# A change to a kernel

A Trainium2 kernel in Tile. Each change is traced through the code before it is run; then its result is given, and at the end why.

## The inputs

From the reference program:

~~~python
kernel_name = 'mk_gnn_resnorm_d2_gnn_r8_10e588'
~~~

The reference program's inputs, by name, type and shape:

~~~text
x: float32 [2500, 256]
src: int32 [82500]
dst: int32 [82500]
edge_type_8: int32 [82500]
edge_weight1: float32 [82500, 1]
L0_gnn_basis: float32 [2, 8, 256, 256]
L0_gnn_coeff: float32 [2, 8, 8]
L0_gnn_bias: float32 [2, 256]
L1_gnn_W_in: float32 [256, 256]
L1_gnn_b_in: float32 [256]
L1_gnn_W_agg: float32 [3, 256, 256]
L1_gnn_W_self: float32 [3, 256, 256]
L1_gnn_b_hid: float32 [3, 256]
L1_gnn_W_out: float32 [256, 256]
L1_gnn_b_out: float32 [256]
~~~

## The kernel

This version passes the check below. Parts that the changes do not touch are left out, as marked.

~~~python
import math
from contextlib import ExitStack
import numpy as np
import concourse.bass as bass
import concourse.tile as tile
from concourse import mybir
from concourse._compat import with_exitstack
F32 = mybir.dt.float32
F16 = mybir.dt.float16
F8 = mybir.dt.float8e4
U8 = mybir.dt.uint8
I32 = mybir.dt.int32
AF = mybir.ActivationFunctionType
OP = mybir.AluOpType
AX = mybir.AxisListType
PSUM = bass.MemoryType.PSUM
DRAM = bass.MemoryType.DRAM
P = 128
N = 2500
E = 82500
D = 256
R = 8
B = 8
EPS = 1e-5
NCH = -(-E // P)
LAST = E - (NCH - 1) * P
NT = -(-N // P)
TRI = [(0, 7), (2, 12), (5, 16)]
QUI = [(0, 7), (2, 12), (5, 16), (9, 20), (12, 25)]
TW, QW = 16, 25
NTRI, NQUI = NCH // 3, NCH // 5
# ... lines 32 to 37 stand in the diff
SC = 32.0
SW = 256.0
# ... lines 40 to 56 stand in the diff
def group_tiles():
    mean = E / N
    def dev(e):
        t = e / E
        return MARGIN * math.sqrt((E - N) * t * (1 - t)) + 40
    lo, hi = [], []
    for g in range(NG):
        e0, e1 = g * GT * 3 * P, min((g + 1) * GT * 3 * P, E) - 1
        lo.append(max(0, math.floor((e0 - dev(e0)) / mean) - 1) // P)
        hi.append((min(N, math.ceil((e1 + dev(e1)) / mean) + 2) - 1) // P)
    return lo, hi
TLO, THI = group_tiles()
NB = len(TRI) + len(QUI) + 1
NF = 2 * NT + 2 * NB + 3
def shape_constants():
    g = np.arange(NCH) // (GT * 3)
    crow = np.stack([np.array(TLO)[g] * P, np.array(THI)[g] * P])
    p = np.arange(P)
    ccol = np.concatenate([(p % TW)[:, None], (p[:, None] % 16 == np.arange(16)[None, :])], 1)
    cmax = np.array([b for _, b in TRI] + [b for _, b in QUI] + [P])
    cmin = np.array([a for a, _ in TRI] + [a for a, _ in QUI] + [0])
# ... lines 78 to 80 left out
class Steps:
    def __init__(self):
        self.work = {}
        self.now = -1
    def at(self, step, fn, *args):
        assert step > self.now
        self.work.setdefault(step, []).append((fn, args))
    def soon(self, steps, fn, *args):
        self.work.setdefault(self.now + steps, []).insert(0, (fn, args))
    def run_until(self, step):
        while self.now < step:
            self.now += 1
            for fn, args in self.work.pop(self.now, ()):
                fn(*args)
def layernorm(nc, pool, y, n, eps):
# ... lines 96 to 102 left out
    nc.vector.tensor_scalar(y[:n], y[:n], mv[:n, 0:1], sd[:n], op0=OP.subtract, op1=OP.mult)
def general(ctx, tc, x, srcT, dstT, etT, nrmT, basis, coeff, bias, w_in, b_in, w_agg, w_self, b_hid,
            w_out, b_out, out, x_d, h_d, x1_d):
    nc = tc.nc
    one = ctx.enter_context(tc.tile_pool(name="g_one", bufs=1))
    two = ctx.enter_context(tc.tile_pool(name="g_two", bufs=2))
    ps_s = ctx.enter_context(tc.tile_pool(name="g_ps_s", bufs=1, space=PSUM))
    ps_o = ctx.enter_context(tc.tile_pool(name="g_ps_o", bufs=1, space=PSUM))
    H = NT // 2
    iota = one.tile([P, H * P], F32, name="g_iota")
    nc.gpsimd.iota(iota, pattern=[[1, H * P]], base=0, channel_multiplier=0,
                   allow_small_or_imprecise_dtypes=True)
    iop = one.tile([P, 1], F32, name="g_iop")
    nc.gpsimd.iota(iop, pattern=[[0, 1]], base=0, channel_multiplier=1,
                   allow_small_or_imprecise_dtypes=True)
    ident = one.tile([P, P], F32, name="g_ident")
    nc.vector.tensor_scalar(ident, iota[:, :P], iop, None, op0=OP.is_equal)
# ... lines 120 to 131 left out
    nrm = one.tile([P, NCH], F32, name="g_nrm")
    nc.sync.dma_start(nrm, nrmT)
# ... lines 134 to 138 left out
    nc.vector.tensor_scalar(srcr, src, float(R), None, op0=OP.mult)
    nc.vector.tensor_add(rel, srcr, rel)
    W0 = one.tile([P, 2, 2, R, D], F32, name="g_W0")
    cb = one.tile([P, B, 2, R], F32, name="g_cb")
    for b in range(B):
        nc.sync.dma_start(cb[:, b], bcast_rows(coeff[16 * b], 2 * R).rearrange("p (l r) -> p l r", l=2))
    for l in range(2):
        for h in range(2):
            for b in range(B):
                bs = two.tile([P, D], F32, name="g_bs")
                nc.sync.dma_start(bs, basis[l, b, h * P:(h + 1) * P])
                for r in range(R):
                    if b == 0:
                        nc.vector.tensor_scalar(W0[:, l, h, r], bs, cb[:, b, l, r:r + 1], None, op0=OP.mult)
                    else:
                        nc.vector.scalar_tensor_tensor(W0[:, l, h, r], bs, cb[:, b, l, r:r + 1], W0[:, l, h, r],
                                                       op0=OP.mult, op1=OP.add)
# ... lines 156 to 163 left out
    deg = one.tile([P, NT], F32, name="g_deg")
# ... lines 165 to 171 left out
    def segment_sum(table, ix, seg, weights, finish):
        for half in range(2):
            acc = ps_s.tile([P, H // 2, 2 * D], F32, name="g_acc")
            for k in range(H // 2):
                nc.tensor.matmul(acc[:, k], zero[:, :P], zero, start=True, stop=False, skip_group_check=True)
            def chunk(c, n):
                m = two.tile([P, 3], F32, name="g_m")
                nc.vector.tensor_scalar(m[:n, 0:1], seg[:n, c], -float(half * H * P), None, op0=OP.add)
                if weights:
                    nc.vector.tensor_copy(m[:n, 1:2], nrm[:n, c])
# ... lines 182 to 191 left out
                S = two.tile([P, H, P], F32, name="g_S")
                nc.vector.tensor_scalar(S[:n].rearrange("p a b -> p (a b)"), iota[:n], m[:n, 0:1], m[:n, 1:2],
                                        op0=OP.is_equal, op1=OP.mult)
                for k in range(H):
                    nc.tensor.matmul(acc[:, k // 2, (k % 2) * D:(k % 2 + 1) * D], S[:n, k], v[:n],
# ... lines 197 to 199 left out
            chunk(slice(NCH - 1, NCH), LAST)
            for k in range(H):
                finish(half * H + k, acc[:, k // 2, (k % 2) * D:(k % 2 + 1) * D])
    def project(h):
        for t in range(NT):
# ... lines 205 to 208 left out
            xr = two.tile([P, R, D], F32, name="g_xr")
            for r in range(0, R, 2):
                po = ps_o.tile([P, 2, D], F32, name="g_po")
                for q in range(2):
                    for f in range(2):
                        nc.tensor.matmul(po[:n, q], yT[:, f, :n], W0[:, layer, f, r + q], start=(f == 0), stop=(f == 1))
# ... lines 215 to 225 left out
    def end_rel(t, acc):
        n = rows_of(t)
        y = two.tile([P, D], F32, name="g_y")
        nc.vector.tensor_add(y[:n], acc[:n], bb[:n, layer])
        if layer == 0:
# ... lines 231 to 240 left out
    for layer in range(2):
        project(h_d[0] if layer else x)
        segment_sum(x_d.rearrange("n r o -> (n r) o"), rel, dst, True, end_rel)
    def end_degree(t, acc):
        nc.vector.tensor_scalar(deg[:, t:t + 1], acc[:, 0:1], 1.0, None, op0=OP.max)
    segment_sum(None, None, srcf, False, end_degree)
    nc.vector.reciprocal(deg, deg)
    def end_mean(t, acc):
        n = rows_of(t)
        y = two.tile([P, D], F32, name="g_y")
        nc.vector.tensor_scalar(y[:n], acc[:n], deg[:n, t:t + 1], None, op0=OP.mult)
        aT = transposed(y, n)
        xt = two.tile([P, D], F32, name="g_xt")
        nc.sync.dma_start(xt[:n], h_d[(layer + 1) % 2][t * P:t * P + n])
        hT = transposed(xt, n)
        z = product([(aT, 1 + 2 * layer), (hT, 2 + 2 * layer)], n, 3 + layer)
        nc.scalar.activation(z[:n], z[:n], AF.Relu)
        if layer < 2:
            nc.sync.dma_start(h_d[layer % 2][t * P:t * P + n], z[:n])
# ... lines 260 to 266 left out
    for layer in range(3):
        segment_sum(h_d[(layer + 1) % 2], dst_i, srcf, False, end_mean)
@with_exitstack
def gnn_kernel(ctx, tc, x, srcT, dstT, etT, nrmT, dst3, dst5, dst5q, dstk, srcr, crow, ccol, cbnd,
               basis, coeff, bias, w_in, b_in, w_agg, w_self, b_hid, w_out, b_out, out):
    nc = tc.nc
    ctx.enter_context(tc.manual_schedule())
    dram = ctx.enter_context(tc.tile_pool(name="dram", bufs=1, space=DRAM))
    wr_d = dram.tile([2, 2, R, D, D], F16, name="wr_d")
    h1_d = dram.tile([N, D], F32, name="h1_d")
    x1_d = dram.tile([N, D], F32, name="x1_d")
    h2_d = dram.tile([N, D], F32, name="h2_d")
    xr_d = dram.tile([N, R, D], F32, name="xr_d")
# ... lines 280 to 282 left out
    xs_d = dram.tile([N, 2 * D], F16, name="xs_d")
    fl = ctx.enter_context(tc.tile_pool(name="fl", bufs=1, side="right"))
    ok = fl.tile([P, NF], F32, name="ok")
    bad = fl.tile([P, 1], I32, name="bad")
    with ExitStack() as fast:
        fast_path(fast, tc, x, srcT, dstT, etT, nrmT, dst3, dst5, dst5q, dstk, srcr, crow, ccol, cbnd,
                  basis, coeff, bias, w_in, b_in, w_agg, w_self, b_hid, w_out, b_out, out,
                  wr_d, h1_d, x1_d, part_d, self_d, ideg_d, xs_d, ok)
    with tc.tile_pool(name="end", bufs=1) as end, tc.tile_pool(name="ps_end", bufs=1, space=PSUM) as ps_end:
        one = end.tile([P, P], F32, name="one")
        nc.vector.memset(one, 1.0)
        s = end.tile([P, 1], F32, name="s")
# ... lines 295 to 297 left out
        nc.vector.tensor_scalar(bad, ps, float(2 * N + P * (2 * NB + 2) + E), None, op0=OP.not_equal)
    v = nc.values_load(bad[0:1, 0:1], min_val=0, max_val=1)
    with tc.If(v > 0):
        with ExitStack() as gctx:
            general(gctx, tc, x, srcT, dstT, etT, nrmT, basis, coeff, bias, w_in, b_in, w_agg, w_self, b_hid,
                    w_out, b_out, out, xr_d, [h1_d, h2_d], x1_d)
def fast_path(ctx, tc, x, srcT, dstT, etT, nrmT, dst3, dst5, dst5q, dstk, srcr, crow, ccol, cbnd,
              basis, coeff, bias, w_in, b_in, w_agg, w_self, b_hid, w_out, b_out, out,
              wr_d, h1_d, x1_d, part_d, self_d, ideg_d, xs_d, ok):
    nc = tc.nc
    keep = ctx.enter_context(tc.tile_pool(name="keep", bufs=1, side="right"))
    AT = keep.tile([P, NT, NPAD], F8, name="AT")
    ATu = AT.bitcast(U8)
    ATi = AT.bitcast(I32)
    both = [keep.tile([P, NT, 2, D], F16, name="both%d" % k) for k in range(2)]
    ATz = AT.rearrange("p a b -> p (a b)").bitcast(F32)
    const = ctx.enter_context(tc.tile_pool(name="const", bufs=1))
    l0 = ctx.enter_context(ExitStack())
    edge = l0.enter_context(tc.tile_pool(name="edge", bufs=1))
    idx = edge.tile([P, NCH], I32, name="idx")
    HEAD = 48
    nc.sync.dma_start(idx[:, :HEAD], srcT[:, :HEAD])
    ident = const.tile([P, P], F32, name="ident")
    iota = const.tile([P, P], F32, name="iota")
# ... lines 322 to 327 stand in the diff
    nodes = const.tile([P, NT], F32, name="nodes")
    nc.gpsimd.iota(nodes, pattern=[[P, NT]], base=-(N // 2), channel_multiplier=1,
                   allow_small_or_imprecise_dtypes=True)
    minus = const.tile([P, NT], F32, name="minus")
    one_c = const.tile([P, 1], F32, name="one_c")
    ccs = const.tile([P, 17], F32, name="ccs")
    eps = const.tile([P, 1], F32, name="eps")
    ones = const.tile([P, P], F16, name="ones")
    id16 = const.tile([P, P], F16, name="id16")
    sws = const.tile([2, P], F16, name="sws")
# ... lines 338 to 344 stand in the diff
    ps_t = l0.enter_context(tc.tile_pool(name="ps_t", bufs=1, space=PSUM))
    ps_acc = l0.enter_context(tc.tile_pool(name="ps_acc", bufs=2, space=PSUM))
# ... lines 347 to 373 stand in the diff
            return
        n = P if c < NCH - 1 else LAST
        g = gpool.tile([P, D], F32, name="g")
        if mode(layer, c) == 1:
            g = g.bitcast(F16)
            table = xs_d
        nc.gpsimd.indirect_dma_start(
            out=g[:n], out_offset=None, in_=table,
            in_offset=bass.IndirectOffsetOnAxis(ap=idx[:n, c:c + 1], axis=0))
        gathered[layer, c] = g
    for c in range(GA):
        gather(0, c, x)
    steps = Steps()
    S1 = NCH + GAP
    prep_ctx = ExitStack()
    prep = prep_ctx.enter_context(tc.tile_pool(name="prep", bufs=1))
    ti = prep.tile([P, NCH], I32, name="ti")
    tj = prep.tile([P, NCH], I32, name="tj")
    tb = prep.tile([P, NCH], I32, name="tb")
    rel3 = prep.tile([P, NCH], F32, name="rel3")
    def keys(c0, c1):
        s = slice(c0, c1)
        nc.sync.dma_start(ti[:, s], dstT[:, s])
        nc.sync.dma_start(tb[:, s], bcast_rows(dst3[c0:c1], c1 - c0))
        nc.sync.dma_start(tj[:, s], etT[:, s])
        nc.sync.dma_start(nrm[:, s], nrmT[:, s])
        if c0:
            nc.sync.dma_start(idx[:, s], srcT[:, s])
    def keys_1(c0, c1):
# ... lines 403 to 412 stand in the diff
        nc.vector.tensor_copy(hi, nrm)
        nc.vector.tensor_sub(nrml, nrm, hi)
    keys(0, HEAD)
    nc.sync.dma_start(ccs, ccol)
# ... lines 417 to 422 stand in the diff
    nc.vector.memset(sws, SW)
    nc.vector.memset(ok, 0.0)
    cf = prep.tile([P, 2, R], F32, name="cf")
    nc.scalar.dma_start(cf.rearrange("p l r -> p (l r)"), coeff)
    mix = prep.tile([P, 2, R, 16], F32, name="mix")
    nc.vector.tensor_mul(mix, cf[:, :, :, None].to_broadcast([P, 2, R, 16]),
                         ccs[:, None, None, 1:17].to_broadcast([P, 2, R, 16]))
    stage = both[1][:, 8:].rearrange("p t q d -> p (t q d)")
    def w_load(l, q):
        bs = stage[:, q % 4 * 4 * D:(q % 4 + 1) * 4 * D].bitcast(F32).rearrange("p (k o) -> p k o", k=2)
        nc.sync.dma_start(bs, basis[l].rearrange("b (i k) o -> (b i) k o", k=16)[:, 2 * q:2 * q + 2])
        return bs
    def w_mix(l, q, bs, pool, name):
        wo = stage[:, (16 + q % 2 * 4) * D:(20 + q % 2 * 4) * D].rearrange("p (q k o) -> p q k o", q=2, k=2)
        pw = pool.tile([P, 2, D], F32, name=name)
        nc.tensor.matmul(pw, mix[:, l].rearrange("p r i -> p (r i)"), bs, start=True, stop=True)
        steps.at(steps.now + (1 if l == 0 else 3), lambda: nc.scalar.mul(wo[:, 0], pw, SW))
        def low():
            nc.vector.scalar_tensor_tensor(wo[:, 1], pw, SW, wo[:, 0], op0=OP.mult, op1=OP.subtract)
            nc.sync.dma_start(wr_d[l].rearrange("t r (i k) o -> (r i) t k o", k=16)[:, :, 2 * q:2 * q + 2], wo)
        steps.at(steps.now + (2 if l == 0 else 5), low)
# ... lines 444 to 449 left out
    def w_first(q):
# ... lines 451 to 453 left out
        if q == 7:
            steps.at(steps.now + 3, load_w, 0)
    for q in range(8):
        steps.at(3 + 2 * q, w_first, q)
    tk = prep.tile([P, NG], I32, name="tk")
    br = both[1][0:1, 2:5].rearrange("p t q d -> p (t q d)").bitcast(F32).rearrange("p (k d) -> p k d", k=3)
    bp = both[1][0:1, 5:8].rearrange("p t q d -> p (t q d)").rearrange("p (q k d) -> p q k d", q=2, k=3)
    def biases():
        nc.vector.tensor_scalar(bp[:, 0], br, SC, None, op0=OP.mult)
        nc.vector.scalar_tensor_tensor(bp[:, 1], br, SC, bp[:, 0], op0=OP.mult, op1=OP.subtract)
        for q in range(2):
            nc.sync.dma_start(b2[q:q + 1], bp[:, q])
    def keys_2():
        keys_1(HEAD, NCH)
    def keys_3():
        nc.sync.dma_start(tk, dstk)
        nc.sync.dma_start(tb, bcast_rows(dst5, NCH))
        nc.sync.dma_start(bq, dst5q)
        nc.sync.dma_start(br[:, :2], bias[None])
# ... lines 473 to 485 stand in the diff
        nc.sync.dma_start(tb if row is dst3 else tb.bitcast(F32), bcast_rows(row, NCH))
    def check(k, m, k_max=None, k_min=None):
        for j in range(m):
            v = rel3[:, j:NCH:m]
            if k_max is not False:
                nc.vector.tensor_reduce(bmx[:, k + j:k + j + 1], v, axis=AX.X, op=OP.max)
            if k_min is not False:
                nc.vector.tensor_reduce(bmn[:, k + j:k + j + 1], v, axis=AX.X, op=OP.min)
    def checks(k):
        if k == 0:
            check(3, 5)
            check_row(dst3)
        elif k == 1:
            nc.vector.tensor_sub(rel3, ti, tb)
            check(0, 3)
            check_row(crow[0])
        elif k == 2:
            nc.vector.tensor_sub(rel3, ti, tb.bitcast(F32))
            check(8, 1, k_max=False)
            check_row(crow[1])
        elif k == 3:
            nc.vector.tensor_sub(rel3, ti, tb.bitcast(F32))
# ... lines 508 to 510 left out
            nc.vector.tensor_tensor(ok[:, 2 * NT:2 * NT + NB], bmn, bnd[:, :NB], op=OP.is_ge)
            nc.vector.tensor_tensor(ok[:, 2 * NT + NB:2 * NT + 2 * NB], bmx, bnd[:, NB:], op=OP.is_lt)
    NZ = NT * NPAD // 4
    ZA = 16
    def zero(k):
        n = NZ // ZA
        nc.scalar.memzero(ATz[:, k * n:(k + 1) * n])
    for k in range(ZA):
        steps.at(1 + 2 * k, zero, k)
    steps.at(4, keys_2)
    steps.at(8, keys_3)
    steps.at(12, parts_of_norms)
    steps.at(12, biases)
    steps.at(20, keys_4)
    w2 = []
    for q in range(8):
        t = 24 * (q // 2 + 4) + 17 + q % 2 * 6
        steps.at(t - 6, lambda q=q: w2.append(w_load(1, q)))
        steps.at(t, lambda q=q: w_mix(1, q, w2[q], ps_t, "pt"))
    for k in range(4):
# ... lines 531 to 552 stand in the diff
        s = ATu[:, :, bass.ds(v, QW)]
        nc.vector.tensor_add(s, s, pbs.pop(q))
    def count_at(c):
        late = c - (NCH - LAGA - 2)
        return c + LAGA if late < 0 else NCH + 20 + late // 2
    for c in range(NCH):
# ... lines 559 to 565 stand in the diff
        n = rows_of(t)
        xs = build.tile([P, D], F32, name="xs", bufs=4)
        nc.sync.dma_start(xs[:n], x[t * P:t * P + n])
        steps.at(steps.now + 3, lambda: nc.scalar.mul(both[0][:n, t, 0], xs[:n], SC))
        def low():
            nc.vector.scalar_tensor_tensor(both[0][:n, t, 1], xs[:n], SC, both[0][:n, t, 0],
                                           op0=OP.mult, op1=OP.subtract)
            nc.sync.dma_start(xs_d[t * P:t * P + n], both[0][:n, t].rearrange("p q d -> p (q d)"))
        steps.at(steps.now + 4, low)
    for t in range(NT):
        steps.at(20 + 2 * t, split_x, t)
    def weighted(layer, c, rows):
        n = P if c < NCH - 1 else LAST
        gathered[layer, c] = g = cpool.tile([P, 2 * D], F16, name="cv")
        nc.scalar.mul(g[:n, :D], rows[:n], nrm[:n, c:c + 1])
        steps.at(steps.now + 1, lambda: nc.vector.scalar_tensor_tensor(
            g[:n, D:], rows[:n], nrm[:n, c:c + 1], g[:n, :D], op0=OP.mult, op1=OP.subtract))
    def pick(layer, c, s):
        st = {}
# ... lines 585 to 587 left out
        def shift():
            st["s"] = hpool.tile([P, 2 * P], F16, name="ss")
            nc.vector.tensor_scalar(st["s"], st["i"], float(-(N // 2)), None, op0=OP.add)
        def hot(t):
            n = rows_of(t)
            st[t] = oh = hpool.tile([P, 2 * P], F16, name="oh", bufs=8)
            if t in PICK_ACT[layer]:
                nc.scalar.activation(oh[:n], st["s"][:n], AF.Abs, bias=minus[:n, t:t + 1])
                nc.scalar.activation(oh[:n], oh[:n], AF.Relu, bias=one_c[:n], scale=-1.0 / SN)
            else:
                nc.vector.tensor_scalar(oh[:n], st["s"][:n], nodes[:n, t:t + 1], 1.0 / SN,
                                        op0=OP.is_equal, op1=OP.mult)
        def mm(t):
# ... lines 601 to 603 left out
            oh = st.pop(t)
            for k in range(2):
                for q in range(2):
                    nc.tensor.matmul(st["p"][:, k], oh[:n, k * P:(k + 1) * P], both[layer][:n, t, q],
                                     start=(t == k == q == 0), stop=(t == NT - 1 and q == 1), skip_group_check=True)
        def out():
            for k in range(2):
                weighted(layer, c + k, st["p"][:, k])
        s -= PLEAD
        steps.at(s - 7, load)
        steps.at(s - 3, shift)
        for t in range(NT):
            steps.at(s + int(PSTEP * t), hot, t)
            steps.at(s + int(PSTEP * t) + 3, mm, t)
        steps.at(s + PLEAD - 3, out)
    for c in PICKS[0]:
        pick(0, c, c)
    for c in PICKS[1]:
        pick(1, c, S1 + c)
    tiles_of, first_group, last_group = [], {}, {}
    for g in range(NG):
        tiles_of.append(range(TLO[g], THI[g] + 1))
        for t in tiles_of[-1]:
# ... lines 627 to 652 stand in the diff
            n = P if c < NCH - 1 else LAST
            k, j = divmod(c, 3)
            a, b = TRI[j]
            g, bank, bt = k // GT, k // 2, k % 2
            if k % GT == 0 and j == 0:
                agg[g] = apool.tile([P, 2, 2 * R, P], F16, name="agg")
# ... lines 659 to 670 stand in the diff
                                     g_[:, h * P:(h + 1) * P], s_.rearrange("p (r d) -> p r d", r=R),
                                     start=(bt == 0 and j == 0 and h == 0 and u == 0),
                                     stop=(j == 2 and u == len(pairs) - 1), skip_group_check=True)
            if j == 2 and (bt == 1 or k == NTRI - 1):
# ... lines 675 to 681 stand in the diff
        def transform(g, part, m, st):
            if part == 0:
                st["pt"] = ps_t.tile([P, D], F32, name="pt")
            for i in range(part * 2, part * 2 + 2):
                for q, t in ((0, 0), (0, 1), (1, 0)):
                    nc.tensor.matmul(st["pt"][:m], agg[g][:, q, i, :m], W[:, t, i // R, i % R],
                                     start=(i == 0 and q == t), stop=(i == 2 * R - 1 and q == 1))
            if part == 7:
                agg.pop(g)
        def select(g, m, st):
            for t in tiles_of[g]:
                st[t] = sel = rpool.tile([P, P], F16, name="sel", bufs=3)
                nc.vector.tensor_scalar(sel[:m], iotah[:m], bk[:m, g:g + 1], -float(P * t),
                                        op0=OP.subtract, op1=OP.is_equal)
        def rows(g, m, st):
            st["rows"] = r = rpool.tile([P, 2, D], F16, name="rows")
            nc.scalar.mul(r[:m, 0], st["pt"][:m], 1.0 / SW)
            steps.at(steps.now + 1, lambda: nc.vector.scalar_tensor_tensor(
                r[:m, 1], st["pt"][:m], 1.0 / SW, r[:m, 0], op0=OP.mult, op1=OP.subtract))
        def begin(g):
            for t in tiles_of[g]:
                if g == first_group[t]:
                    acc[t] = ps_acc.tile([P, D], F32, name="acc")
                    nc.tensor.matmul(acc[t], ones[:2], b2[:, layer], start=True, stop=False)
        def spread(g, m, st):
            for t in tiles_of[g]:
                for q in range(2):
                    nc.tensor.matmul(acc[t], st[t][:m], st["rows"][:m, q], start=False,
                                     stop=(g == last_group[t] and q == 1))
        for c in range(NCH):
# ... lines 712 to 719 stand in the diff
        end = 0
        for g in range(NG):
            m = min(GT, NTRI - g * GT) * TW
            e = s0 + min((g + 1) * GT * 3, NCH) - 1
            if g == 0 and layer == 0:
                e += 8
            st = {}
            for part in range(8):
                steps.at(e + 6 + part, transform, g, part, m, st)
            steps.at(e + 8, select, g, m, st)
            steps.at(e + 12, begin, g)
            steps.at(e + 14, rows, g, m, st)
            steps.at(e + 16, spread, g, m, st)
# ... lines 733 to 739 stand in the diff
            h = rpool.tile([P, D], F32, name="rows")
            if t % 2 or t < NT - 2:
                nc.scalar.activation(h[:n], acc.pop(t)[:n], AF.Relu, scale=1.0 / SN)
            else:
                nc.vector.tensor_scalar(h[:n], acc.pop(t)[:n], 0.0, 1.0 / SN, op0=OP.max, op1=OP.mult)
            nc.sync.dma_start(h1_d[t * P:t * P + n], h[:n])
            steps.at(steps.now + 1, lambda: nc.scalar.mul(both[1][:n, t, 0], h[:n], SN))
            steps.at(steps.now + 2, lambda: nc.vector.scalar_tensor_tensor(
# ... lines 748 to 756 stand in the diff
    bh = const.tile([P, 3, 2], F32, name="bh")
    hT = both[0].rearrange("p t q d -> p (t q d)").rearrange("p (q f n) -> p q f n", q=2, f=2)
    Wm = both[1].rearrange("p t q d -> p (t q d)")[:, :6 * 4 * D].rearrange("p (m q f d) -> p m q f d", m=6, q=2, f=2)
    def weights(k):
        return Wm[:, k - 1] if k else env["W0"]
    matrices = (w_self[0], w_agg[0], w_self[1], w_agg[1], w_self[2], w_agg[2], w_out)
    l02 = ExitStack()
    env = {}
    def open_2():
        l01.close()
        hp = ctx.enter_context(tc.tile_pool(name="hp", bufs=1, side="right"))
        hl[0] = hp.tile([P, NT, 2, D], F16, name="hl0")
        env["W0"] = hp.tile([P, 2, 2, D], F16, name="W0")
        env["one"] = l02.enter_context(tc.tile_pool(name="l02a", bufs=1))
        env["work"] = l02.enter_context(tc.tile_pool(name="work", bufs=2))
        env["ps_m"] = l02.enter_context(tc.tile_pool(name="ps_m", bufs=1, space=PSUM))
        env["ps_p"] = l02.enter_context(tc.tile_pool(name="ps_p", bufs=1, space=PSUM))
        env["Win"] = env["one"].tile([P, 2, 2, D], F16, name="Win")
        split_w(w_in, env["Win"])
        env["bo"] = bo_bc = env["one"].tile([P, D], F32, name="bo_bc")
        nc.sync.dma_start(bo_bc, bcast_rows(b_out, D))
    def layernorm(pool, y, n, okc, low):
# ... lines 779 to 787 left out
        def rest():
            nc.vector.reciprocal(sd[:n], sd[:n])
            nc.vector.tensor_scalar(y[:n], y[:n], mv[:n, 0:1], sd[:n], op0=OP.subtract, op1=OP.mult)
        return root, rest
    def finish_2(s, t, acc):
# ... lines 793 to 798 left out
        def a():
            work = env["work"]
            st["y"] = y = work.tile([P, D], F32, name="y")
            nc.vector.scalar_tensor_tensor(y[:n], acc.pop(t)[:n], 1.0 / SC, st["x"][:n], op0=OP.mult, op1=OP.add)
# ... lines 803 to 811 left out
        def d():
            st["xT"] = xT = env["work"].tile([P, 2, 2, P], F16, name="xT")
            nc.scalar.mul(xT[:, 0, :, :n], st["pT"][:, :, :n], SC)
        def d2():
            nc.vector.scalar_tensor_tensor(st["xT"][:, 1, :, :n], st["pT"][:, :, :n], SC, st["xT"][:, 0, :, :n],
                                           op0=OP.mult, op1=OP.subtract)
# ... lines 818 to 824 left out
        def f():
            nc.scalar.mul(hl[0][:n, t, 0], st["ph"][:n], 1.0 / SW)
        def g():
            nc.vector.scalar_tensor_tensor(hl[0][:n, t, 1], st["ph"][:n], 1.0 / SW, hl[0][:n, t, 0],
                                           op0=OP.mult, op1=OP.subtract)
        def turn():
            st["px"] = px = env["ps_m"].tile([P, 2, 2, P], F16, name="pm")
# ... lines 832 to 836 left out
        def end():
            nc.vector.tensor_add(st["y"][:n], st["y"][:n], env["bo"][:n])
            nc.sync.dma_start(x1_d[d0:d0 + n], st["y"][:n])
        for (t0, t1), (start, _) in zip(PARTS, BATCH):
            assert not t0 <= t < t1 or s + 13 < S1 + start, (t, s + 13 - S1)
        steps.at(s - 3, fetch)
        for k, fn in zip((0, 2, 3, 6, 7, 8, 9, 11, 12, 13, 14, 15), (a, a2, b, c, d, d2, e, f, g, end, turn, turned)):
            steps.at(s + k, fn)
        for j, _, start in EARLY_SELF:
            assert t // 4 != j or s + 15 < S1 + start, (t, s + 15 - S1)
        return s + 15
    def flip(i, j0):
        js = range(j0, min(j0 + 2, NT))
# ... lines 850 to 869 left out
    def whole(i, k):
        n = NPAD // 2
        u = ATi[:, i, k * n // 4:(k + 1) * n // 4]
        if i == k == 0:
            env["bits"] = env["one"].tile([P, n // 4], I32, name="bits")
            env["deg"] = env["one"].tile([P, NT, 2], F32, name="deg")
# ... lines 876 to 880 left out
    def degrees():
        bits, one = env["bits"], env["one"]
        mn, mx = [one.tile([P, 1], F32, name=n) for n in ("mn", "mx")]
        dg = one.tile([P, NT], F32, name="dg")
# ... lines 885 to 889 left out
        for k, fn in enumerate((
                lambda: nc.vector.tensor_scalar(bits, bits, 0xF0F0F0F0 - (1 << 32), None, op0=OP.bitwise_and),
                lambda: nc.vector.tensor_scalar(bits, bits, 0, None, op0=OP.is_equal),
# ... lines 893 to 900 left out
            steps.at(steps.now + 2 + k, fn)
    def early(b, u):
        j, h = divmod(u, 2)
# ... lines 904 to 923 left out
        s, gap = BATCH[b]
        s += S1 + u * gap
# ... lines 926 to 936 left out
    def early_self(j, o):
# ... lines 938 to 942 left out
            nc.sync.dma_start(self_d[j, o], sf)
        steps.at(steps.now + 2, out)
    for j, o, start in EARLY_SELF:
        steps.at(S1 + start, early_self, j, o)
    steps.at(count_at(NCH - 1) + 9, open_2)
    def split_w(m, dst):
        wt = env["work"].tile([P, 2 * D], F32, name="old").rearrange("p (h o) -> p h o", h=2)
        nc.sync.dma_start(wt, m.rearrange("(h p) o -> p h o", p=P))
        steps.at(steps.now + 4, lambda: nc.scalar.mul(dst[:, 0], wt, SW))
        steps.at(steps.now + 6, lambda: nc.vector.scalar_tensor_tensor(
            dst[:, 1], wt, SW, dst[:, 0], op0=OP.mult, op1=OP.subtract))
    def scale_bias():
        with nc.allow_non_contiguous_dma(reason="bias vectors by partition"):
            nc.sync.dma_start(bh, b_hid.rearrange("l (h p) -> p l h", p=P))
        nc.vector.tensor_scalar(bh, bh, SC, None, op0=OP.mult)
    steps.at(S1 + 42, scale_bias)
    steps.at(S1 + 430, lambda: split_w(matrices[0], weights(0)))
    assert PICKS[1][-1] < 612
    steps.at(S1 + 612, split_w, matrices[1], weights(1))
# ... lines 962 to 969 stand in the diff
            steps.at(s, flip, i, j0)
            s += 2
    assert s <= S1 + BATCH[0][0]
    for b in range(len(PARTS)):
        for u in range(2 * NDB):
            early(b, u)
# ... lines 976 to 984 stand in the diff
    lp = ctx.enter_context(tc.tile_pool(name="lp", bufs=1))
    lw = ctx.enter_context(tc.tile_pool(name="lw", bufs=2))
    ps_g = ctx.enter_context(tc.tile_pool(name="ps_g", bufs=2, space=PSUM))
    ps_w = ctx.enter_context(tc.tile_pool(name="ps_w", bufs=2, space=PSUM))
    ps_x = ctx.enter_context(tc.tile_pool(name="ps_x", bufs=2, space=PSUM))
    hl[1] = lp.tile([P, NT, 2, D], F16, name="hl1")
    def split_rest(k):
        dst = weights(k)
        wt = lw.tile([P, 2 * D], F32, name="tmp", bufs=5).rearrange("p (h o) -> p h o", h=2)
        nc.sync.dma_start(wt, matrices[k].rearrange("(h p) o -> p h o", p=P))
        nc.scalar.mul(dst[:, 0], wt, SW)
        nc.vector.scalar_tensor_tensor(dst[:, 1], wt, SW, dst[:, 0], op0=OP.mult, op1=OP.subtract)
    class Block:
        def __init__(self, l, d0, w):
            self.l, self.d0, self.w = l, d0, w
            self.first = PARTS[-1][1] if l == 0 else 0
            self.tiles = range(d0 // P, -(-(d0 + w) // P))
        def fetch(self):
            w, d0 = self.w, self.d0
# ... lines 1004 to 1024 left out
        def aggregate(self, ss):
            if ss[0] == self.first:
                self.pg = ps_g.tile([P, 2, DB], F32, name="pg")
            for s in ss:
                k = rows_of(s)
                for h in range(2):
                    for q in range(2):
                        nc.tensor.matmul(self.pg[:, h, :self.w], hl[self.l % 2][:k, s, q, h * P:(h + 1) * P],
                                         AT[:k, s, self.d0:self.d0 + self.w],
                                         start=(s == self.first and q == 0), stop=(s == NT - 1 and q == 1))
        def mean(self):
            w = self.w
            self.agh = lw.tile([P, 2, 2, DB], F16, name="agh")
# ... lines 1038 to 1049 left out
        def weigh(self, o):
            l, w, s = self.l, self.w, slice(self.d0, self.d0 + self.w)
            pw = ps_w.tile([P, DB], F32, name="pw")
            early = bool(self.selfs)
            if not early:
                weigh_part(pw, w, weights(2 * l), hT[:, :, :, s], o, True, False)
            weigh_part(pw, w, weights(2 * l + 1), self.agh[:, :, :, :w], o, early, True)
            h32 = lw.tile([P, DB], F32, name="h32")
            if early:
                nc.vector.tensor_add(h32, pw, self.selfs[o])
            nc.scalar.activation(h32[:, :w], (h32 if early else pw)[:, :w], AF.Relu, bias=bh[:, l, o:o + 1],
                                 scale=1.0 / SW)
            self.h32 = getattr(self, "h32", []) + [h32]
        def store_h(self):
            w, s = self.w, slice(self.d0, self.d0 + self.w)
# ... lines 1065 to 1067 left out
        def turn(self, t):
            n = rows_of(t)
            if self.l < 2:
                px = ps_x.tile([P, 2, 2, P], F16, name="px")
# ... lines 1072 to 1085 left out
            nc.vector.scalar_tensor_tensor(xr[:n], px[:n], 1.0 / (SC * SW), xr[:n], op0=OP.mult, op1=OP.add)
            for fn in layernorm(lw, xr, n, NT + t, False):
# ... lines 1088 to 1092 left out
    def weigh_0(bl):
        bl.fetch_x1()
        bl.weigh(0)
    def weigh_1(bl):
        bl.weigh(1)
# ... lines 1098 to 1101 left out
    for j, bl in enumerate(first):
        blocks[j + 1].fetch()
        bl.aggregate(range(bl.first, NT))
# ... lines 1105 to 1113 left out
    after = {14: [2, 2, 1, 1, 1, 1, 2, 2, 2, 0], 6: [0, 1, 1, 0, 1, 1, 1, 1, 0, 0]}
    for i in range(NDB, len(blocks)):
# ... lines 1116 to 1119 left out
        for k in range(NT // 2):
            bl.aggregate(range(2 * k, 2 * k + 2))
            for _ in range(counts[k]):
                if side:
                    side.pop(0)()
            if rest and k % 3 == 2:
                split_rest(rest.pop(0))
        assert not side
# ... lines 1128 to 1133 left out
def kernel(**inputs):
# ... lines 1135 to 1162 left out
    tri = np.concatenate([first[::3], np.repeat(first[-1:], NG * GT - NTRI)])
# ... lines 1164 to 1167 left out
    for name in _INS:
        a = np.asarray(inputs[name])
        if name == 'L0_gnn_coeff':
            a = np.repeat(a.transpose(2, 0, 1).reshape(B, 2 * R), 16, axis=0)
# ... lines 1172 to 1177 left out
~~~

## The check

Each version is built for the chip and then run in the instruction-level simulator with its race detector on. The run must end, and the outputs must be finite and agree with the reference within bounds. A version can fail by a data race, a semaphore race, a deadlock, NaN or inf, wrong values, a read of memory that it has not written, or a refusal by the build. The simulator fills memory that was never written with NaN and refuses most reads of bytes that still belong to an earlier tile. Tile gives a tile its slot at its first write; tiles of one tag take their slots in the order in which the code first writes them, while other ready work may be reordered; a deadlock over slots is found when the kernel is built. The race detector takes semaphore waits and drains, with what follows from them, as order. Queue order serves between TensorE's matmuls and transposes, except in the row-tile case below; on another engine it does not order a compute instruction's write after an earlier compute instruction's read, whatever the distance. It also counts as data races, when nothing orders them, two engines on one PSUM bank and 32-partition quadrant, reads included; two matmuls from different row tiles of one tiling mode into one bank and quadrant; and two Pool instructions in which different Q7 cores both read or both write the same 16 partitions, the cores being counted from each operand's start partition. A wait on an engine's compute instruction covers its earlier compute instructions. Most reads of SBUF or PSUM bytes last written under another tensor's name are refused, padding included.

## Change 1, to the kernel above

~~~diff
--- before.py
+++ after.py
@@ -32,6 +32,9 @@
 assert NTRI * 3 == NCH and NQUI * 5 == NCH
 GT = 8
 NG = -(-NTRI // GT)
+NKEY = -(-NTRI // 4) * 4
+NKEYA = -(-NQUI // 2) * 2
+NSL = -(-NCH // 4) * 4
 NPAD = N + 28
 DB = 512
 NDB = -(-N // DB)
@@ -40,17 +43,19 @@
 SN = 256.0
 MARGIN = 4.8
 GA = 15
-SA = 8
+SA = 6
+HA = 10
 CA = 3
 GAP = 36
 LAGA = 34
 PARTS = [(0, 6), (6, 12), (12, 16)]
-BATCH = [(320, 12), (442, 14), (584, 6)]
+WHOLE = 3.2
+BATCH = [(366, 8), (442, 14), (584, 6)]
 PICKS = [range(110, 636, 32), range(12, 600, 32)]
 PICK_ACT = [(), ()]
 PSTEP = 1.45
 PLEAD = int(NT * PSTEP) + 7
-HEADS = (90, 96)
+HEAD0 = 90
 EARLY_SELF = [(j, o, 448 + 14 * (2 * j + o)) for j in range(3) for o in range(2)] + [(3, 0, 656), (3, 1, 659)]
 def rows_of(t):
     return min(P, N - t * P)
@@ -322,6 +327,7 @@
     nc.gpsimd.iota(iota, pattern=[[1, P]], base=0, channel_multiplier=0,
                    allow_small_or_imprecise_dtypes=True)
     iotah = const.tile([P, P], F16, name="iotah")
+    iota4 = const.tile([P, P, 4], F16, name="iota4")
     iop = const.tile([P, 1], F32, name="iop")
     nc.gpsimd.iota(iop, pattern=[[0, 1]], base=0, channel_multiplier=1,
                    allow_small_or_imprecise_dtypes=True)
@@ -338,7 +344,7 @@
     b2 = const.tile([2, 3, D], F16, name="b2")
     gpool = l0.enter_context(tc.tile_pool(name="gpool", bufs=GA + 2))
     cpool = l0.enter_context(tc.tile_pool(name="cpool", bufs=5))
-    spool = l0.enter_context(tc.tile_pool(name="spool", bufs=SA + 5))
+    h4pool = l0.enter_context(tc.tile_pool(name="h4pool", bufs=7))
     apool = l0.enter_context(tc.tile_pool(name="apool", bufs=2))
     rpool = l0.enter_context(tc.tile_pool(name="rpool", bufs=2))
     ps_a = l0.enter_context(tc.tile_pool(name="ps_a", bufs=2, space=PSUM))
@@ -347,27 +353,29 @@
     ps_h = l0.enter_context(tc.tile_pool(name="ps_h", bufs=1, space=PSUM))
     hpool = l0.enter_context(tc.tile_pool(name="hpool", bufs=2))
     nrm = edge.tile([P, NCH], F32, name="nrm")
-    key = edge.tile([P, NCH], F32, name="key")
+    key = edge.tile([P, 3, NKEY], F16, name="key")
+    key32 = edge.tile([P, HEAD0], F32, name="key32")
     bk = edge.tile([P, NG], F32, name="bk")
     W = edge.tile([P, 2, 2, R, D], F16, name="W")
     l01 = ExitStack()
     build = l01.enter_context(tc.tile_pool(name="build", bufs=1))
-    bwork = l01.enter_context(tc.tile_pool(name="bwork", bufs=12))
+    spool = l01.enter_context(tc.tile_pool(name="spool", bufs=SA + 5))
+    bwork = l01.enter_context(tc.tile_pool(name="bwork", bufs=8))
     ps_b = l01.enter_context(tc.tile_pool(name="ps_b", bufs=2, space=PSUM))
-    iota16 = build.tile([P, NT * 13], F16, name="iota16")
-    nc.gpsimd.iota(iota16, pattern=[[1, NT * 13]], base=0, channel_multiplier=0,
+    iota2 = build.tile([P, NT * 13, 2], F16, name="iota2")
+    nc.gpsimd.iota(iota2, pattern=[[1, NT * 13], [0, 2]], base=0, channel_multiplier=0,
                    allow_small_or_imprecise_dtypes=True)
     nrml = build.tile([P, NCH], F32, name="nrml")
-    sl = build.tile([P, NCH], F32, name="sl")
-    keyA = build.tile([P, NCH], F32, name="keyA")
+    sl = build.tile([P, NSL], F16, name="sl")
+    keyA = build.tile([P, 5, NKEYA], F16, name="keyA")
     bq = build.tile([1, NQUI], I32, name="bq")
     bmx = build.tile([P, NB], F32, name="bmx")
     bmn = build.tile([P, NB], F32, name="bmn")
     def mode(layer, c):
         if c in picked[layer]:
             return 2
-        return layer + 1 if c >= HEADS[layer] else 0
-    assert HEADS[0] % 6 == 0 and HEADS[0] <= PICKS[0][0]
+        return layer + 1 if layer or c >= HEAD0 else 0
+    assert HEAD0 % 6 == 0 and HEAD0 <= PICKS[0][0]
     gathered, picked = {}, [{c + k for c in PICKS[l] for k in range(2)} for l in range(2)]
     def gather(layer, c, table):
         if c in picked[layer]:
@@ -403,10 +411,12 @@
         s = slice(c0, c1)
         nc.vector.tensor_sub(rel3[:, s], ti[:, s], tb[:, s])
         for j, (a, b) in enumerate(TRI):
-            s = slice(c0 + j, c1, 3)
-            nc.vector.tensor_scalar(key[:, s], tj[:, s], float(b - a), float(a), op0=OP.mult, op1=OP.subtract)
+            s, k = slice(c0 + j, c1, 3), key[:, j, c0 // 3:c1 // 3]
+            nc.vector.tensor_scalar(k, tj[:, s], float(b - a), float(a), op0=OP.mult, op1=OP.subtract)
+            nc.vector.tensor_add(k, k, rel3[:, s])
+        h = min(c1, HEAD0)
+        nc.vector.tensor_copy(key32[:, c0:h].rearrange("p (i j) -> p j i", j=3), key[:, :, c0 // 3:h // 3])
         s = slice(c0, c1)
-        nc.vector.tensor_add(key[:, s], key[:, s], rel3[:, s])
         nc.vector.tensor_scalar(nrm[:, s], nrm[:, s], SN, None, op0=OP.mult)
     def parts_of_norms():
         hi = tj.bitcast(F16)[:, :NCH]
@@ -417,6 +427,7 @@
     nc.vector.tensor_scalar(ident, iota, iop, None, op0=OP.is_equal)
     nc.vector.tensor_copy(id16, ident)
     nc.vector.tensor_copy(iotah, iota)
+    nc.vector.tensor_copy(iota4, iota[:, :, None].to_broadcast([P, P, 4]))
     keys_1(0, HEAD)
     nc.vector.memset(eps, EPS)
     nc.vector.memset(ones, 1.0)
@@ -473,13 +484,13 @@
         nc.sync.dma_start(br[:, 2], b_in[None])
     def keys_4():
         nc.vector.tensor_scalar(tj, idx, 127, None, op0=OP.bitwise_and)
-        nc.vector.tensor_copy(sl, tj)
+        nc.vector.tensor_copy(sl[:, :NCH], tj)
         nc.vector.tensor_scalar(tj, idx, 7, None, op0=OP.logical_shift_right)
         nc.vector.tensor_sub(rel3, ti, tb)
         for j, (a, b) in enumerate(QUI):
-            s = slice(j, NCH, 5)
-            nc.vector.tensor_scalar(keyA[:, s], tj[:, s], float(b - a), float(a), op0=OP.mult, op1=OP.subtract)
-        nc.vector.tensor_add(keyA, keyA, rel3)
+            s, k = slice(j, NCH, 5), keyA[:, j, :NQUI]
+            nc.vector.tensor_scalar(k, tj[:, s], float(b - a), float(a), op0=OP.mult, op1=OP.subtract)
+            nc.vector.tensor_add(k, k, rel3[:, s])
         nc.vector.tensor_copy(bk, tk)
         nc.vector.tensor_scalar(bk, bk, ccs[:, 0:1], None, op0=OP.add)
     def check_row(row):
@@ -531,22 +542,28 @@
         steps.at(400 + 8 * k, checks, k)
     steps.at(430, prep_ctx.close)
     pbs, ohs_, ohd_ = {}, {}, {}
+    nc.vector.memset(key[:, :, NTRI:], 0.0)
+    nc.vector.memset(keyA[:, :, NQUI:], 0.0)
+    nc.vector.memset(sl[:, NCH:], 0.0)
     def count_hot(c):
-        n = P if c < NCH - 1 else LAST
-        a, b = QUI[c % 5]
-        w = b - a
-        ohs_[c] = ohs = bwork.tile([P, P], F16, name="ohs")
-        nc.vector.tensor_scalar(ohs[:n], iota16[:n, :P], sl[:n, c:c + 1], None, op0=OP.is_equal)
-        ohd_[c] = ohd = bwork.tile([P, NT * 13], F16, name="ohd")
-        nc.vector.tensor_scalar(ohd[:n, :NT * w], iota16[:n, :NT * w], keyA[:n, c:c + 1], None, op0=OP.is_equal)
+        if c % 4 == 0:
+            ohs_[c // 4] = ohs = bwork.tile([P, P, 4], F16, name="ohs", bufs=3)
+            nc.vector.tensor_tensor(ohs, iota4, sl[:, None, c:c + 4].to_broadcast([P, P, 4]), op=OP.is_equal)
+        q, j = divmod(c, 5)
+        if q % 2 == 0:
+            a, b = QUI[j]
+            w = NT * (b - a)
+            ohd_[q // 2, j] = ohd = bwork.tile([P, NT * 13, 2], F16, name="ohd")
+            nc.vector.tensor_tensor(ohd[:, :w], iota2[:, :w], keyA[:, None, j, q:q + 2].to_broadcast([P, w, 2]),
+                                    op=OP.is_equal)
     def count_mm(c):
         n = P if c < NCH - 1 else LAST
         q, j = divmod(c, 5)
         a, b = QUI[j]
         if j == 0:
             pbs[q] = ps_b.tile([P, NT, QW], F32, name="pb")
-        nc.tensor.matmul(pbs[q][:, :, a:b], ohs_.pop(c)[:n],
-                         ohd_.pop(c)[:n, :NT * (b - a)].rearrange("p (s d) -> p s d", s=NT),
+        nc.tensor.matmul(pbs[q][:, :, a:b], ohs_[c // 4][:n, :, c % 4],
+                         ohd_[q // 2, j][:n, :NT * (b - a), q % 2].rearrange("p (s d) -> p s d", s=NT),
                          start=(j == 0), stop=(j == 4), skip_group_check=True)
     def count_add(q):
         v = nc.vector.value_load(bq[0:1, q:q + 1], min_val=0, max_val=N)
@@ -559,7 +576,7 @@
         steps.at(count_at(c), count_hot, c)
         steps.at(count_at(c) + 3, count_mm, c)
         if c % 5 == 4:
-            steps.at(count_at(c) + 8, count_add, c // 5)
+            steps.at(count_at(c) + (8 if count_at(c) < NCH else 4), count_add, c // 5)
     nc.vector.tensor_scalar(minus, nodes, -1.0, None, op0=OP.mult)
     nc.vector.memset(one_c, 1.0 / SN)
     def split_x(t):
@@ -627,26 +644,33 @@
             first_group.setdefault(t, g)
             last_group[t] = g
     def l0_layer(layer, s0, table, finalize):
-        acc, agg, S_, psA_ = {}, {}, {}, {}
-        def hot(c):
+        acc, agg, H_, S_, psA_ = {}, {}, {}, {}, {}
+        def hot(i, j):
+            w = R * (TRI[j][1] - TRI[j][0])
+            H_[i, j] = H = h4pool.tile([P, R * 11, 4], F16, name="H")
+            nc.vector.tensor_tensor(H[:, :w], iota4[:, :w], key[:, None, j, 4 * i:4 * i + 4].to_broadcast([P, w, 4]),
+                                    op=OP.is_equal)
+        def weigh(c):
             n = P if c < NCH - 1 else LAST
-            a, b = TRI[c % 3]
-            w, m = R * (b - a), mode(layer, c)
-            S_[c] = S = spool.tile([P, R * 11], F32, name="S")
+            k, j = divmod(c, 3)
+            w, m = R * (TRI[j][1] - TRI[j][0]), mode(layer, c)
             if m == 0:
-                nc.vector.tensor_scalar(S[:n, :w], iota[:n, :w], key[:n, c:c + 1], nrm[:n, c:c + 1],
+                S_[c] = S = spool.tile([P, R * 11], F32, name="S")
+                nc.vector.tensor_scalar(S[:n, :w], iota[:n, :w], key32[:n, c:c + 1], nrm[:n, c:c + 1],
                                         op0=OP.is_equal, op1=OP.mult)
+                S_[c] = [S[:n, :w]]
                 return
-            S_[c] = S = S.bitcast(F16).rearrange("p (q k) -> p q k", q=2)
+            H = H_[k // 4, j][:n, :w, k % 4]
+            if m == 2 and layer:
+                S_[c] = [H]
+                return
+            S = spool.tile([P, R * 11], F32, name="S").bitcast(F16).rearrange("p (q k) -> p q k", q=2)
+            S_[c] = S = [S[:n, q, :w] for q in range(2)]
             if m == 1:
-                nc.vector.tensor_scalar(S[:n, 0, :w], iotah[:n, :w], key[:n, c:c + 1], None, op0=OP.is_equal)
-                def weight():
-                    nc.scalar.mul(S[:n, 1, :w], S[:n, 0, :w], nrml[:n, c:c + 1])
-                    nc.scalar.mul(S[:n, 0, :w], S[:n, 0, :w], nrm[:n, c:c + 1])
-                steps.at(steps.now + 2, weight)
+                nc.scalar.mul(S[1], H, nrml[:n, c:c + 1])
+                nc.scalar.mul(S[0], H, nrm[:n, c:c + 1])
             else:
-                nc.vector.tensor_scalar(S[:n, 0, :w], iotah[:n, :w], key[:n, c:c + 1], 1.0 if layer else SN,
-                                        op0=OP.is_equal, op1=OP.mult)
+                nc.scalar.mul(S[0], H, SN)
         def convert(c):
             weighted(layer, c, gathered[layer, c])
         def scatter(c):
@@ -659,12 +683,11 @@
             if bt == 0 and j == 0:
                 psA_[bank] = ps_a.tile([P, 2 * R, 2 * TW], F32, name="psA")
             G, S = gathered.pop((layer, c)), S_.pop(c)
-            w = R * (b - a)
             if mode(layer, c) == 0:
-                pairs = [(G[:n], S[:n, :w])]
+                pairs = [(G[:n], S[0])]
             else:
-                G, S = [G[:n, :D], G[:n, D:]], [S[:n, q, :w] for q in range(2)]
-                pairs = [(G[0], S[0]), (G[1], S[0])] + [(G[0], S[1])] * (mode(layer, c) == 1)
+                G = [G[:n, :D], G[:n, D:]]
+                pairs = [(G[0], S[0]), (G[1], S[0])] + [(G[0], S[-1])] * (mode(layer, c) == 1)
             for h in range(2):
                 for u, (g_, s_) in enumerate(pairs):
                     nc.tensor.matmul(psA_[bank][:, h * R:(h + 1) * R, bt * TW + a:bt * TW + b],
@@ -675,7 +698,7 @@
                 o = (k % GT - bt) * TW
                 hi, lo = [agg[g][:, q, :, o:o + (bt + 1) * TW] for q in range(2)]
                 ps = psA_.pop(bank)[:, :, :(bt + 1) * TW]
-                scale = 1.0 if layer else 1.0 / SN if c >= HEADS[0] else SC / SN
+                scale = 1.0 if layer else 1.0 / SN if c >= HEAD0 else SC / SN
                 steps.soon(2, lambda: nc.scalar.mul(hi, ps, scale))
                 steps.at(steps.now + 4, lambda: nc.vector.scalar_tensor_tensor(
                     lo, ps, scale, hi, op0=OP.mult, op1=OP.subtract))
@@ -712,8 +735,11 @@
             s = s0 + c
             if c + GA < NCH:
                 steps.at(s, gather, layer, c + GA, table)
-            if c + SA < NCH:
-                steps.at(s, hot, c + SA)
+            i, j = divmod(c, 12)
+            if j < 3 and i:
+                steps.at(s - HA + j, hot, i, j)
+            if c >= SA:
+                steps.at(s - SA, weigh, c)
             steps.at(s, scatter, c)
             if mode(layer, c) == 2 and c not in picked[layer]:
                 steps.at(s - CA, convert, c)
@@ -733,7 +759,12 @@
             for t in tiles_of[g]:
                 if g == last_group[t]:
                     end = max(end, finalize(e + 18, t, acc))
-        return hot, end
+        def start():
+            for j in range(3):
+                hot(0, j)
+            for c in range(SA):
+                weigh(c)
+        return start, end
     def finish_1(s, t, acc):
         n = rows_of(t)
         def a():
@@ -748,9 +779,8 @@
                 both[1][:n, t, 1], h[:n], SN, both[1][:n, t, 0], op0=OP.mult, op1=OP.subtract))
         steps.at(s, a)
         return s
-    hot, end1 = l0_layer(0, 0, x, finish_1)
-    for c in range(SA):
-        hot(c)
+    start, end1 = l0_layer(0, 0, x, finish_1)
+    start()
     assert end1 < S1 - 2
     steps.run_until(end1)
     hl = [None, None]
@@ -962,8 +992,8 @@
     s = S1 + 16
     for i in range(NT):
         for k in range(2):
-            steps.at(s, whole, i, k)
-            s += 2
+            steps.at(s + int(WHOLE * (2 * i + k)), whole, i, k)
+    s += int(WHOLE * 2 * NT)
     steps.at(s, degrees)
     for i in range(NT):
         for j0 in range(i, NT, 2):
@@ -976,9 +1006,8 @@
     load_w(1)
     for c in range(GA):
         gather(1, c, h1_d)
-    hot, end2 = l0_layer(1, S1, h1_d, finish_2)
-    for c in range(SA):
-        hot(c)
+    start, end2 = l0_layer(1, S1, h1_d, finish_2)
+    start()
     steps.run_until(max(end2, max(steps.work)))
     l02.close()
     l0.close()
~~~

### Trace

1. Hunks in diff order.
- Constants: `NKEY`=216 (NTRI=215), `NKEYA`=130 (NQUI=129), `NSL`=648 (NCH=645); SA 8→6, `HA`=10, `WHOLE`=3.2, `BATCH[0]`=(366, 8), `HEAD0`=90.
- Buffers: new `iota4` [P,128,4] F16; new `h4pool` (7 bufs); `spool` moves from `l0` to `l01` (11 bufs); `key` becomes F16 [P,3,216], `key32` is new; `iota2`, `sl` and `keyA` are F16; bwork drops to 8 bufs.
- `mode`: layer 1 is mode 2 everywhere.
- `keys_1`, `keys_4`: rank by rank into the new layouts; three pad memsets.
- `count_hot`, `count_mm`: one-hots for 4 or 2 chunks at once; `count_add` comes earlier in the tail.
- `hot` is split into `hot(i, j)` and `weigh(c)`; the scatter operands are lists; `start` is new.
- `whole` is spaced by 3.2 steps.

2. Who writes `key` and `key32`? `keys_1(0, 48)` writes `key[:, j, 0:16]` from columns j, j+3, ..., 16 of them, then `key32[:, 0:48]`. `keys_2` at step 4 writes `key[:, j, 16:215]`, and slice(48+j, 645, 3) has 199 entries, which matches. There h=90, so `key32[:, 48:90]` takes 3x14 values from `key[:, :, 16:30]`. The memset fills index 215. All partitions are written, so the full-partition reads in `hot` find data. The last read is `key[:, None, 2, 212:216]`, inside 216. In order, `hot(4, 0)` needs index 16 at step 48-10=38, after step 4. Closed.

3. Does F16 lose a key? Valid keys lie below 88 (8x11), and those of `keyA` below 260 (20x13); both are integers under 2048 and exact. The intermediate `tj*(b-a)-a` is equally small. A key outside its window stays an integer too large or negative and matches nothing; node ids near 2500 may round by one, still far from 88 or 260. `iota2` counts to 259, exact. Both inputs of the compare are F16 SBUF tensors starting at partition 0, which is legal on VectorE and leaves the start quadrants equal. Closed.

4. `sl` and `keyA`: `keys_4` at step 20 writes `sl[:, :645]` and `keyA[:, j, :129]`; the memsets fill the rest. `count_hot(0)` is at step 34. Its last reads are `sl[:, 644:648]` and `keyA[:, j, 128:130]`, both in range. `count_mm(644)` reads `ohs_[161][:68, :, 0]` and `ohd_[64, 4][:68, :260, 0]`, both written over all 128 partitions. Strides of 4 and 2 F16 elements run along the free dimension, so partitions still come from dim 0. Closed.

5. `ohs` slots (3). Steady state: written at step 34+4m, last matmul 6 steps later, next writes at +4 and +8; two live. Tail, two chunks per step: `ohs` 152 (c=608) is written at 642 and last read for c=611 at 666+3=669. 153 is at 666, 154 at 668 and 155 at 670, after 669. 153 is last read at 671 and 156 is written at 672. No cycle.

6. `ohd` slots (8). Pair m, rank j, is written at 34+10m+j and last read 8 steps later, so five or six are live. Tail: (60,4) lives to 668; (61,0..4) are written 665 to 667 and last read 671 to 673; (62,0) is written at 670 and (62,1..2) at 671, by which time (60,4) is free, making at most eight. (62,3..4) at 672 follow the matmuls at 671. Fits.

7. `pb`, 2 banks. Does the add at +4 come before the last matmul? Matmul j=4 is at +3, so no. q=121 is added at 669, while q=123 first writes at 671. q=120 is added at 646 (604 is at 638, below 645, so +8); q=122 starts at 668. The slots turn over in program order. The last add is 682+4=686, and `open_2` is at 691.

8. H slots (7). `hot(i, j)` runs at s0+12i+2j-10, for j=2 at 12i-6; `weigh(12i+2)` at 12i-4 follows. For j=0, hot is at 12i-10 and weigh at 12i-6. In layer 1 the scatter reads H directly, until 12i+11. H(i+1, ·) come at 12i+2, +4 and +6 and H(i+2, 0) at 12i+14, so six are live. `Steps.at`: the first future hot is step 2 (now -1), or 683 (now 662). Closed.

9. `spool` closes with `l01` at 691 while layer 1 continues: does layer 1 use it? `mode(1, c)` is 2 always, and `if m == 2 and layer:` returns with `[H]` before either `spool.tile`. Layer 0 scatters its last chunk at step 644. With weigh at s-6, seven S tiles are live out of 11. `l01` is entered after every `l0` pool and `prep` closes at 430, so the stack order holds. Closed.

10. Scatter operands. Mode 0: `S[0]` F32 with F32 G. Mode 1: `S[0]` twice and `S[-1]`=`S[1]`, `nrml` from step 12 with the first use at 84. Mode 2 in layer 0: H times SN. Mode 2 in layer 1: H is 1 at a hit, as before, and `weighted` applies `nrm`; the scale stays 1.0. The removed `w` has no other reader in the printed lines. For c<96 in layer 1, `convert` now runs at S1+c-3, from 678 on, its second half at 679, scatter at 681. `cpool` holds about four `cv` tiles of 5. Closed.

11. `whole`: S1+16 to S1+140, after the last add at 686 (S1+5). `degrees` is at S1+144. Flips: 110 of them at 2 steps end at S1+364, and the assert needs ≤ S1+366. Batch 0 issues at 366..438, below 442. The asserts in `finish_2` only loosen. How `early` spreads its matmuls over a gap of 8 is in lines left out.

12. SBUF in bytes per partition, layer 0 peak, 32-byte rounding. Right: AT 50560, both 40960, flags 288: 91808. Left: const about 5120 with `iota4` 1024; edge 23392; gpool 17408; cpool 5120; h4pool 4928; apool 16384; rpool 2816; hpool about 7168 (one tile unseen); build 11040; spool 3872; bwork 3072+8320=11392; prep 11584. Left is 120224, total 212032, against 224-16, about 208 KiB. It fits by about 960 bytes, with some tiles unseen.

13. The layer 1 phase changes by +4928+1024-4576-896=+480 bytes against a total whose `work` tiles are partly unseen. It cannot be formed; the growth is small.

14. Tail details: `count_mm` no longer pops, so tiles stay only in a dict; they are released by their accessors. PSUM pools are unchanged in number and shape. ScalarE now weighs from H, and its S writes and the matmuls that read them are ordered by Tile's dependencies.

15. No fault is found in indices, slot order, unwritten reads or values. The riskiest new access is layer 1's direct read of H through the `l01` close, closed by `S_[c] = [H]` before `spool.tile` and by six live tiles of 7. What remains is space: step 12 leaves under 1 KiB, with unseen tiles. The forecast is a pass.

Verdict before the run: it passes the check (chance of passing: 83 in 100).

### Result

The version passed the check.

## Why change 1 passed

A near version deadlocked:

~~~text
DeadlockException: Deadlock detected!
Tile pb_15837 (needed by I-15838, InstMatmult from kernel.py::565) is waiting for a slot of tag 'pb' (without tag= or offset=, a tile's tag is its name) of pool 'ps_b' (bufs=2); all of that tag's slots are held by pb_15580, pb_15813.
Tile ohd_15852 (needed by I-15853, InstTensorTensor from kernel.py::557) is waiting for a slot of tag 'ohd' (without tag= or offset=, a tile's tag is its name) of pool 'bwork' (bufs=8); all of that tag's slots are held by ohd_15788, ohd_15796, ohd_15800, ohd_15802, ohd_15804, ohd_15829, ohd_15840, ohd_15842.
[cut]
~~~

From that version to this one:

~~~diff
--- before.py
+++ after.py
@@ -51,5 +51,5 @@
 PARTS = [(0, 6), (6, 12), (12, 16)]
 WHOLE = 3.2
-BATCH = [(366, 8), (448, 13), (584, 6)]
+BATCH = [(366, 8), (442, 14), (584, 6)]
 PICKS = [range(110, 636, 32), range(12, 600, 32)]
 PICK_ACT = [(), ()]
@@ -577,5 +577,5 @@
         steps.at(count_at(c) + 3, count_mm, c)
         if c % 5 == 4:
-            steps.at(count_at(c) + 8, count_add, c // 5)
+            steps.at(count_at(c) + (8 if count_at(c) < NCH else 4), count_add, c // 5)
     nc.vector.tensor_scalar(minus, nodes, -1.0, None, op0=OP.mult)
     nc.vector.memset(one_c, 1.0 / SN)
~~~

The tail of the counting work was the easiest place to break. From chunk 609 on, `count_at` issues two chunks per step. Chunk 609 closes block q=121 with its matmul at step 668, and q=123 first writes its `pb` at 671 (chunk 615).

`ps_b` has two slots, so q=121 must be released first. `(8 if count_at(c) < NCH else 4)` puts its `count_add` at 669. With the near version's `+ 8` it comes at 673.

The near message shows the result. `pb_15837` waits while `pb_15580` and `pb_15813` hold both slots, likely q=123 against q=121 and q=122. `ohd_15852` waits on eight held tiles, likely the five of pair 61 and three of pair 62. Its write, due at 672, precedes on VectorE the add at 673 that would free `pb`. The matmuls that would free `ohd` are the blocked q=123 matmul itself, which reads the first tile of pair 61, and those behind it. That closes the cycle.

The deciding rule fits the message: a slot is free only after its tile's last accessor, and the waits must not form a cycle. In the passing version `ohd` reaches exactly eight at 671, and the matmuls at 671 free two slots for the writes at 672. A cycle found while building leaves no program for a chip.

The trace in hindsight. Steps 6 and 7 decided it: the add of q=121 at 669, before q=123 at 671, and eight `ohd` tiles at most.

Step 6, "five or six are live": in the steady state at most five are. Step 3, "matches nothing": this is false in general. The key is `et*(b-a) - a + rel`, so a `rel` just outside its window can land on a neighbouring relation's column; the `check` bounds and the `general` path guard against that, before and after the change. Step 12, "3072+8320=11392": under its own 32-byte rounding an `ohd` tile of 1040 bytes takes 1056, so eight take 8448 and `bwork` 11520. That takes step 12's estimated total to 212160 and its room 128 bytes below "about 960 bytes".

The pass settles the space doubts of steps 12 and 13, which rested on tiles in left-out lines, and the doubt of step 11 about the hidden body of `early`.

To carry over. When one-hot tiles come to serve several chunks and the tail issues two chunks per step, compare the step of each PSUM tile's releasing add with the first write two blocks later, and count the operand slots that VectorE must fill before that add.
